# A change to a kernel

A Trainium2 kernel in raw Bass. Each change is traced through the code before it is run; then its result is given, and at the end why.

## The inputs

From the reference program:

~~~python
kernel_name = 'mk_gnn_preln_d4_gnn_r8_d6eeb2'
~~~

The reference program's inputs, by name, type and shape:

~~~text
x: float32 [1250, 512]
src: int32 [21250]
dst: int32 [21250]
edge_attr_128: float32 [21250, 128]
edge_weight: float32 [21250]
edge_weight1: float32 [21250, 1]
L0_gnn_W_self: float32 [512, 512]
L0_gnn_W_neigh: float32 [512, 512]
L0_gnn_bias: float32 [512]
L0_gnn_gamma: float32 [512]
L0_gnn_beta: float32 [512]
L1_gnn_W1: float32 [512, 256]
L1_gnn_b1: float32 [256]
L1_gnn_W2: float32 [256, 512]
L1_gnn_b2: float32 [512]
L2_gnn_W1: float32 [512, 640]
L2_gnn_b1: float32 [512]
L2_gnn_W2: float32 [512, 512]
L2_gnn_b2: float32 [512]
L2_gnn_W_ih: float32 [1536, 512]
L2_gnn_W_hh: float32 [1536, 512]
L2_gnn_b_ih: float32 [1536]
L2_gnn_b_hh: float32 [1536]
L2_gnn_gamma: float32 [512]
L2_gnn_beta: float32 [512]
L2_gnn_run_mean: float32 [512]
L2_gnn_run_var: float32 [512]
L3_gnn_W: float32 [512, 512]
L3_gnn_b: float32 [512]
~~~

## The kernel

This version passes the check below. Parts that the changes do not touch are left out, as marked.

~~~python
from contextlib import ExitStack
import numpy as np
import concourse.bass as bass
from concourse import mybir
F32 = mybir.dt.float32
I32 = mybir.dt.int32
F32R = mybir.dt.float32r
BF16 = mybir.dt.bfloat16
ALU = mybir.AluOpType
ACT = mybir.ActivationFunctionType
AX_X = mybir.AxisListType.X
P = 128
N = 1250
E = 21250
D = 512
DH = 256
DE = 128
NT = -(-N // P)
KT = D // P
# ... lines 20 to 25 left out
CELLS = NT * NT
# ... lines 27 to 30 left out
AW = CELLS * P
SPARE = 2
SPAN = 512 // (CELLS + 1)
SPANS = -(-J // SPAN)
# ... lines 35 to 47 left out
def numbered(names):
    return {name: n for n, name in enumerate(names)}
def build_gnn(nc, x_in, src_in, dst_in, attr_in, w_in, w1_in, w_self, w_neigh, b0, gamma0, beta0,
              w1_1, b1_1, w2_1, b2_1, w1_2, b1_2, w2_2, b2_2, w_ih, w_hh, b_ih, b_hh,
              gamma2, beta2, mean2, var2, w_3, b_3, out):
    cell_rows = nc.dram_tensor("cell_rows", (P * (CELL_CHUNKS + SPARE), 4), F32, kind="Internal").ap()
    dst_rows = nc.dram_tensor("dst_rows", (P * (DST_CHUNKS + SPARE), EW), F32, kind="Internal").ap()
    p_rows = nc.dram_tensor("p_rows", (NT * P, D), F32, kind="Internal").ap()
    stored_blocks = ["w1h", "hh0", "hh1", "hh2", "w3"]
    wt_names = stored_blocks + ["m0", "m1", "m2"]
    gru_names = ["hh0", "hh1", "hh2", "m0", "m1", "m2"]
    gru_dram = nc.dram_tensor("wt_gru", (P, len(gru_names) * KT * D), F32, kind="Internal").ap()
    wt_dram = {n: nc.dram_tensor("wt_" + n, (P, KT * D), F32, kind="Internal").ap() for n in wt_names if n not in gru_names}
    for n, name in enumerate(gru_names):
        wt_dram[name] = gru_dram[:, n * KT * D:(n + 1) * KT * D]
    c_dram = [nc.dram_tensor(f"c{k}", (P, D), F32, kind="Internal").ap() for k in range(3)]
    z_dram = nc.dram_tensor("z", (P, NT * D), F32, kind="Internal").ap()
    ys_dram = nc.dram_tensor("ys", (P, NT * D), F32, kind="Internal").ap()
    adj3_dram = nc.dram_tensor("adj3", (P, AW), F32, kind="Internal").ap()
    w1e_dram = nc.dram_tensor("wt_w1e", (P, D), F32, kind="Internal").ap()
    with ExitStack() as ctx:
        def sb(name, shape, dt=F32):
            return ctx.enter_context(nc.sbuf_tensor(name, shape, dt))
        def sem(name):
            return ctx.enter_context(nc.semaphore(name))
# ... lines 73 to 87 left out
        arena = sb("arena", [P, 2 * AW + 3 * NT * D])
# ... lines 89 to 95 left out
        ws = sb("ws", [P, 2, KT, D])
        high = sb_under("high", [P, 4, D], F32R)
        tiles = sb("tiles", [P, 4, D])
        vec = sb("vec", [P, 3, D])
# ... lines 100 to 115 left out
        dinv = sb("dinv", [P, NT])
# ... lines 117 to 124 left out
        adj3 = adj.rearrange("p (m c d) -> p m c d", m=2, c=CELLS)
# ... lines 126 to 167 left out
        before = temp(B1)
# ... lines 169 to 179 left out
        spare = arena[:, 3 * AW:]
        ohs = spare[:, 0:GROUP * P].rearrange("p (c s) -> p c s", c=GROUP)
        ohd_a = spare[:, GROUP * P:(GROUP + 12) * P].rearrange("p (c m d) -> p c m d", c=4, m=3)
        ohd_b = tiles[:].rearrange("p b f -> p (b f)")[:, 0:12 * P].rearrange("p (c m d) -> p c m d", c=4, m=3)
        deg_parts = spare[:, 0:2 * NT * P].rearrange("p (m t d) -> p m t d", m=2, t=NT)
        def ohd(k, n):
            return ohd_a[:, k:k + n] if k < 4 else ohd_b[:, k - 4:k - 4 + n]
        hf = h.rearrange("p t d -> p (t d)")
        w2_raw = hf[:, 0:KT * D].rearrange("p (k f) -> p k f", k=KT)
        m_out = hf[:, KT * D:2 * KT * D].rearrange("p (k f) -> p k f", k=KT)
        b2_wide = hf[:, 2 * KT * D:2 * KT * D + D].rearrange("p (k f) -> p k f", k=KT)
        c_out = hf[:, 2 * KT * D + D:2 * KT * D + 2 * D]
        b2_col = vec[:, 0, 0:KT]
        early = adj[:, 0:6 * D].rearrange("p (b f) -> p b f", b=6)
        he, ye = early[:, 0:4], early[:, 4:6]
        y0 = tiles[:, 2:4]
        hT = tiles[:, 0:2].rearrange("p b (k n) -> p b k n", k=KT)
        g1 = g[:, 0:NT * DH].rearrange("p (t f) -> p t f", t=NT)
        x1 = g[:, NT * DH:2 * NT * DH].rearrange("p (t f) -> p t f", t=NT)
# ... lines 199 to 205 stand in the diff
        gru_end = low.shape[1] + 6 * KT * D
        acur = [gru_end]
        def adj_part(words):
            a = adj[:, acur[0]:acur[0] + words]
            acur[0] += words
            return a
        rows = adj_part(GROUP * D).rearrange("p (c f) -> p c f", c=GROUP)
        erow = adj_part(GROUP * EW).rearrange("p (c f) -> p c f", c=GROUP)
        erow_far = ws[:, 1].rearrange("p k f -> p (k f)")[:, 0:GROUP * EW].rearrange("p (c f) -> p c f", c=GROUP)
        erowT = adj_part(4 * P).rearrange("p (c f) -> p c f", c=4)
        w1e_sb = adj_part(D)
        def edge_rows(k, n=1):
            bank = erow if k % WIDE < GROUP else erow_far
            return bank[:, k % GROUP:k % GROUP + n]
        def lows(k):
            return k - k // 4
        hot_far = free[:, 2 * D:2 * D + 2 * P].rearrange("p (c f) -> p c f", c=2)
# ... lines 223 to 251 left out
        wt_stored = [sem(f"wt_stored{k}") for k in range(2)]
        vec_loaded = sem("vec_loaded")
# ... lines 254 to 257 left out
        step = sem("step")
        totals_ready = sem("totals_ready")
        order_ready = [sem(f"order_ready{k}") for k in range(2)]
        sorted_all = sem("sorted_all")
        vec_folded = sem("vec_folded")
        x1_ready = sem("x1_ready")
        square_ready, root_ready = sem("square_ready"), sem("root_ready")
        sums_clear = sem("sums_clear")
        for_act, act_read = sem("for_act"), sem("act_read")
        for_dve, dve_read = sem("for_dve"), sem("dve_read")
        pool_passed = sem("pool_passed")
        c_scattered = [[sem(f"c_scattered{a}_{k}") for k in range(SPAN)] for a in range(2)]
        cells_indexed, edges_indexed = sem("cells_indexed"), sem("edges_indexed")
        cells_loaded = sem("cells_loaded")
        e_loaded = [sem(f"e_loaded{k}") for k in range(2)]
        e_ready = sem("e_ready")
        e_scattered = [sem(f"e_scattered{k}") for k in range(COL)]
        x_free = sem("x_free")
        src_distance, src_hot = sem("src_distance"), sem("src_hot")
        dst_hot, weighted = sem("dst_hot"), sem("weighted")
# ... lines 278 to 284 stand in the diff
        he_ready = sem("he_ready")
        he_stored = [sem(f"he_stored{k}") for k in range(4)]
        ye_stored = [sem(f"ye_stored{k}") for k in range(2)]
        z_loaded = [sem(f"z_loaded{k}") for k in range(2)]
        norm_ready = sem("norm_ready")
        ys_loaded = [sem(f"ys_loaded{k}") for k in range(2)]
        y_used = sem("y_used")
# ... lines 292 to 298 stand in the diff
        g_landed = [sem(f"g_landed{k}") for k in range(GROUP)]
        erow_landed = [sem(f"erow_landed{k}") for k in range(WIDE // 4)]
        turned, turned_read = sem("turned"), sem("turned_read")
        hot_distance = sem("hot_distance")
        edge_mm, msg_added, high_ready, msg_ready = sem("edge_mm"), sem("msg_added"), sem("high_ready"), sem("msg_ready")
        hot_ready, summed, sums_added = sem("hot_ready"), sem("summed"), sem("sums_added")
        gru_loaded = sem("gru_loaded")
        weight_high, weight_low = sem("weight_high"), sem("weight_low")
        part_turned, part_high, part_low = sem("part_turned"), sem("part_high"), sem("part_low")
        b1_loaded = sem("b1_loaded")
        w1e_loaded = sem("w1e_loaded")
        vec2_loaded = sem("vec2_loaded")
        gate_in, gate_out = sem("gate_in"), sem("gate_out")
        x_done = sem("x_done")
        stored = sem("stored")
# ... lines 314 to 320 stand in the diff
            if name[0:2] == "ih":
# ... lines 322 to 329 stand in the diff
        act_jobs += [("h2T", t) for t in range(NT)]
        act_jobs += [("agg3T", t) for t in range(NT)]
        A = numbered(act_jobs)
        dve_jobs = ["before", "total"] + [("slot", g) for g in range(SPANS)] + ["prefix2", "tables"] + [("ys", t) for t in range(NT)]
        def sums_then(a, y):
            order = [(a, 0), (a, 1)]
            for t in range(NT):
                order += ([(a, t + 2)] if t + 2 < NT else []) + [(y, t)]
            return order
        dve_jobs += [("y0", t) for t in range(NT)]
        dve_jobs += [("x1", t) for t in range(NT)] + sums_then("a1", "y1")
        dve_jobs += [("p2", t) for t in range(NT)]
        for t in range(NT):
            dve_jobs += [("hn", t), ("r", t), ("z", t), ("in", t)]
        dve_jobs += sums_then("agg3", "y3")
        V = numbered(dve_jobs)
        root_jobs = [("he", t) for t in range(NT)]
        for t in range(NT):
            root_jobs += [("y0", t), ("h1", t)] + (["dinv"] if t == DINV_AFTER else [])
        root_jobs += [(kind, t) for t in range(NT) for kind in ("n1", "h2")] + ["bn"] + [("h3", t) for t in range(NT)]
        ROOT = numbered(root_jobs)
        A_LOW3 = [1] + [NT + 1 + t for t in range(1, NT)]
        wj = {b: A[("w", b, KT - 1 if b else 4)] + 1 for b in range(len(blocks))}
        raw_src = {"w1h": w1_2, "ih0": w_ih, "ih1": w_ih, "ih2": w_ih, "hh0": w_hh, "hh1": w_hh,
                   "hh2": w_hh, "w3": w_3, "self": w_self, "neigh": w_neigh}
        def act_bank(job):
            return pb[A[job] % 4]
        def dve_bank(job):
            return pb[4 + V[job] % 4]
        def part_bank(kind, t):
            return pb[(0 if kind == "hgT" else 2) + t % 2]
# ... lines 361 to 363 left out
        def store_weights(sp, n):
            sp.wait_ge(act_read, wj[n])
            if n == 0:
                sp.dma_start(w1e_dram, tiles[:, 0]).then_inc(wt_stored[0], 16)
            sp.dma_start(wt_dram[blocks[n][0]], ws[:, n % 2].rearrange("p k f -> p (k f)")).then_inc(wt_stored[n % 2], 16)
        @block.sync
        def _(sp):
# ... lines 371 to 384 left out
            part = zd // 6
            dz = dst_rows.rearrange("(p c) w -> p (c w)", p=P)
            for k in range(6):
                sp.dma_start(dz[:, k * part:(k + 1) * part], h.rearrange("p t d -> p (t d)")[:, 0:part]).then_inc(zeroed, 16)
            for n, (name, third) in enumerate(blocks):
                if n >= 2:
                    sp.wait_ge(for_act, wj[n - 2])
                wide = DE + D if name == "w1h" else D
# ... lines 393 to 400 left out
                if n == len(blocks) - 1:
                    sp.wait_ge(b2_ready, 1)
                    for k, v in enumerate((b0, gamma0, beta0)):
                        sp.dma_start(vec[:, k], v.rearrange("(a f) -> a f", a=1).to_broadcast([P, D])).then_inc(vec_loaded, 16)
# ... lines 405 to 409 left out
                if blocks[n - 2][0][0:2] == "ih":
                    gate = blocks[n - 2][1]
                    sp.wait_ge(act_read, A[("c", gate)] + 1)
                    sp.dma_start(wt_dram[f"m{gate}"], m_out.rearrange("p k f -> p (k f)")).then_inc(m_stored, 16)
                    sp.dma_start(c_dram[gate], c_out).then_inc(m_stored, 16)
            for t in range(1, NT + 2):
                if t <= NT:
                    sp.wait_ge(act_read, A[("zs", t - 1)] + 1)
                    sp.dma_start(z_dram[:, (t - 1) * D:t * D], he[:, (t - 1) % 4]).then_inc(he_stored[(t - 1) % 4], 16)
                if t >= 2:
                    sp.wait_ge(dve_read, V[("ys", t - 2)] + 1)
# ... lines 421 to 430 left out
            sp.wait_ge(for_dve, V[("ys", NT - 1)] + 1)
            for k in range(4):
                sp.wait_ge(he_stored[k], 16 * ((NT + 3 - k) // 4))
            sp.dma_start(ws[:].rearrange("p b k f -> p (b k f)"), z_dram[:, 0:2 * KT * D]).then_inc(z_loaded[0], 16)
# ... lines 435 to 450 left out
            def store3(k):
                part3 = slice(edges3[k], edges3[k + 1])
# ... lines 453 to 470 left out
            sp.wait_ge(wt_stored[0], 16 * 4)
            sp.wait_ge(wt_stored[1], 16 * 2)
            sp.wait_ge(m_stored, 16 * 6)
            sp.wait_ge(for_dve, V[("a1", NT - 1)] + 1)
            sp.dma_start(b1_v, b1_2.rearrange("(a f) -> a f", a=1).to_broadcast([P, D])).then_inc(b1_loaded, 16)
            for v, row in ((bx_v, b_ih[0:D]), (by_v, b_ih[D:2 * D]), (bz_v, b_ih[2 * D:3 * D]),
                           (bw_v, b_hh[2 * D:3 * D]), (sc_v, gamma2), (sh_v, beta2)):
                sp.dma_start(v, row.rearrange("(a f) -> a f", a=1).to_broadcast([P, D])).then_inc(vec2_loaded, 16)
# ... lines 479 to 481 left out
            sp.wait_ge(h_ready, 2 * NT)
            sp.dma_start(vec[:, 0], b_hh[0:D].rearrange("(a f) -> a f", a=1).to_broadcast([P, D])).then_inc(vec2_loaded, 16)
            sp.dma_start(vec[:, 1], b_hh[D:2 * D].rearrange("(a f) -> a f", a=1).to_broadcast([P, D])).then_inc(vec2_loaded, 16)
            edge_t = dst_rows.rearrange("(p c) w -> p c w", p=P)
            def rows_turn(i, n=WIDE, between=None):
                for q in range(n // 4):
                    at_least(sp, turned, WIDE * i + 4 * q - 12)
                    sp.sem_inc(rows_passed, 1)
                    at_least(sp, g_ready, WIDE // 4 * i + q - 3)
                    sp.sem_inc(rows_passed, 1)
                    at_least(sp, hot_ready, WIDE * i + 4 * q - 12)
                    sp.sem_inc(rows_passed, 1)
# ... lines 494 to 496 left out
            for t in range(NT):
# ... lines 498 to 501 left out
                sp.wait_ge(dve_read, V[("p2", t)] + 1)
# ... lines 503 to 515 left out
            sp.dma_start(vec[:, 0], mean2.rearrange("(a f) -> a f", a=1).to_broadcast([P, D])).then_inc(vec2_loaded, 16)
            sp.dma_start(vec[:, 1], var2.rearrange("(a f) -> a f", a=1).to_broadcast([P, D])).then_inc(vec2_loaded, 16)
            sp.dma_start(vec[:, 2], b_3.rearrange("(a f) -> a f", a=1).to_broadcast([P, D])).then_inc(vec_loaded, 16)
            sp.wait_ge(for_dve, V[("hn", NT - 1)] + 1)
# ... lines 520 to 524 left out
            sp.dma_start(ws[:, 0].rearrange("p k f -> p (k f)"), wt_dram["w3"]).then_inc(w3_loaded, 16)
# ... lines 526 to 534 left out
        def _(pool):
            def passed():
                pool.sem_inc(pool_passed, 1)
# ... lines 538 to 610 left out
            def weights_turn(i, with_column=None):
                for q in range(TURN // 2):
# ... lines 613 to 615 left out
                    nc.gpsimd.tensor_tensor(hot[:, :, 1:3], hot[:, :, 0:1].to_broadcast([P, 2, 2, P]),
                                            cellm[:, bass.ds(TURN * i + 2 * q, 2), 2:4].unsqueeze(3).to_broadcast([P, 2, 2, P]),
# ... lines 618 to 642 left out
            pool.wait_ge(h_ready, 2 * NT)
# ... lines 644 to 678 left out
        def _(act):
            def copy_job(job, dst, src=None):
                act.wait_ge(for_act, A[job] + 1)
                b = act_bank(job)
                nc.scalar.copy(dst, b[:, 0:src] if src else b[:]).then_inc(act_read, 1)
# ... lines 684 to 689 left out
            for n in range(len(blocks)):
                m = n - 2
                if 0 <= m < len(stored_blocks):
                    act.wait_ge(wt_stored[m % 2], 16 * (m // 2 + 1) + (16 if m % 2 == 0 else 0))
                elif m >= 0:
                    act.wait_ge(for_act, A[("c", blocks[m][1])] + 1)
# ... lines 696 to 698 left out
                for k in range(KT):
                    copy_job(("w", n, k), ws[:, n % 2, k])
                if n == 0:
                    copy_job(("w", 0, 4), tiles[:, 0])
                if blocks[n][0][0:2] == "ih":
# ... lines 704 to 706 left out
                    for k in range(KT):
                        copy_job(("m", gate, k), m_out[:, k])
                    copy_job(("c", gate), c_out)
            def flat(t4):
                return t4.rearrange("p k n -> p (k n)")
            def one_hot_sources():
                def turn(i):
                    for q in range(TURN // 2):
                        at_least(act, block_done, TURN * i + 2 * q - 6)
                        for k in (2 * q, 2 * q + 1):
                            ins = nc.scalar.activation(ohs[:, k], iota1[:], ACT.Abs,
                                                       bias=cellm[:, bass.ds(TURN * i + k, 1), 0:1].rearrange("p a w -> p (a w)"))
                        ins.then_inc(src_distance, 1)
                        act.wait_ge(src_distance, TURN // 2 * i + q + 1)
                        two = ohs[:, 2 * q:2 * q + 2].rearrange("p c s -> p (c s)")
                        nc.scalar.activation(two, two, ACT.Relu, bias=1.0, scale=-1.0).then_inc(src_hot, 1)
                turn(0)
                with act.Fori(1, CELL_CHUNKS // TURN) as i:
                    turn(i)
            act.wait_ge(wt_stored[0], 32)
            for t in range(NT):
                if t >= 2:
                    act.wait_ge(for_dve, V[("ys", t - 2)] + 1)
                copy_job(("hsT", t), flat(hT[:, t % 2]))
                if t + 2 < NT:
                    root(("he", t + 2), one_rstd[:])
                if t:
                    copy_job(("zs", t - 1), he[:, (t - 1) % 4])
            copy_job(("zs", NT - 1), he[:, (NT - 1) % 4])
            act.wait_ge(cells_loaded, 16)
            act.wait_ge(for_act, wj[len(blocks) - 1])
            one_hot_sources()
            copy_job("deg0", deg[:, 0:NT], NT)
            def load_ys(t):
# ... lines 741 to 746 stand in the diff
                root(("y0", t), one_rstd[:])
                if 1 <= t < NT - 1:
                    act.wait_ge(y_used, t)
                    load_ys(t + 1)
                root(("h1", t), rstd[:, t:t + 1])
# ... lines 752 to 781 stand in the diff
                copy_job(("a1T", t), flat(a1T[:, t % 2]), DH)
            turned1(0)
            for t in range(NT):
                if t + 1 < NT:
                    turned1(t + 1)
                if t < NT - 1:
                    root(("n1", t), one_rstd[:])
                    root(("h2", t), one_rstd[:])
            act.wait_ge(for_dve, V[("a1", NT - 1)] + 1)
            for t in range(NT):
                if t >= 2:
                    act.wait_ge(for_dve, V[("p2", t - 2)] + 1)
                copy_job(("h2T", t), flat(h2T[:, t % 2]))
                if t == 0:
                    root(("n1", NT - 1), one_rstd[:])
                if t == 2:
                    root(("h2", NT - 1), one_rstd[:])
# ... lines 799 to 807 left out
            def hot(c, k):
# ... lines 809 to 812 left out
                nc.scalar.activation(hot_dst[:, k % 4], hot_far[:, k % 2], ACT.Relu, bias=1.0, scale=-1.0).then_inc(hot_ready, 1)
# ... lines 814 to 829 left out
            def high_of_turned(kind, t):
                if t:
                    act.wait_ge(for_dve, V[("hn" if kind == "hgT" else "in", t - 1)] + 1)
                act.wait_ge(part_turned, 2 * t + (1 if kind == "hgT" else 2))
                nc.scalar.copy(high[:, 0 if kind == "hgT" else 2], part_bank(kind, t)[:]).then_inc(part_high, 1)
# ... lines 835 to 837 left out
            def high_matrix(t):
                act.wait_ge(adj3_loaded[t % 2], 16 * (t // 2 + 1))
                if t >= 2:
                    act.wait_ge(for_dve, V[("agg3", t - 2)] + 1)
                nc.scalar.copy(a3[:, t % 2, 0], adj_part3[:, t % 2]).then_inc(high3, 1)
            def high_rows(k):
                act.wait_ge(h_ready, 2 * NT + k + 1)
# ... lines 845 to 852 left out
            root("bn", vec[:, 1])
            for t in range(NT):
# ... lines 855 to 861 left out
                if t == NT - 1:
                    act.wait_ge(for_dve, V[("in", t)] + 1)
# ... lines 864 to 874 left out
            def turned3(t):
                if t >= 2:
                    act.wait_ge(for_dve, V[("y3", t - 2)] + 1)
                copy_job(("agg3T", t), flat(hT[:, t % 2]))
# ... lines 879 to 884 left out
        def _(pe):
            def to_act(job):
                at_least(pe, act_read, A[job] - 3)
                return act_bank(job)
            def to_dve(job):
                at_least(pe, dve_read, V[job] - 3)
                return dve_bank(job)
            def turn_tile(job, tile):
                b = to_act(job)
                k = tile.shape[-1] // P
                for q in range(k):
                    ins = nc.tensor.transpose(b[:, q * P:(q + 1) * P], tile[:, q * P:(q + 1) * P], ident[:])
                ins.then_inc(for_act, 1)
            def sort_products(job, cols):
                b = to_dve(job)
                nc.tensor.matmul(b[:, 0:cols], tri, ptot[:, 0:cols], start=True, stop=True)
                nc.tensor.matmul(b[:, 128:128 + cols], onesq, ptot[:, 0:cols], start=True, stop=True).then_inc(for_dve, 1)
            def linear(job, parts, wide):
                b, done = (to_dve(job), for_dve) if job in V else (to_act(job), for_act)
                n = sum(x.shape[1] for x, _ in parts)
                m = 0
                for x, w in parts:
                    for k in range(x.shape[1]):
                        ins = nc.tensor.matmul(b[:, 0:wide], x[:, k], w[:, k], start=m == 0, stop=m == n - 1)
                        m += 1
                ins.then_inc(done, 1)
            def turn_weights(n):
                pe.wait_ge(raw_loaded[n % 2], 16 * (n // 2 + 1))
                for k in range(5 if n == 0 else KT):
                    b = to_act(("w", n, k))
                    f = (k * P) % 640
                    for o in range(KT):
                        ins = nc.tensor.transpose(b[:, o * P:(o + 1) * P], wst[:, n % 2, o, f:f + P], ident[:])
                    ins.then_inc(for_act, 1)
# ... lines 919 to 922 left out
            def count_span(g):
                n = columns(g) * B1
                for job, left in (("before", later[:, SPANS - 1 - g:SPANS - 1 - g + P]), ("total", ones_b)):
                    ins = nc.tensor.matmul(dve_bank(job)[:, 0:n], left, hot_span(g, columns(g)), start=g == 0, stop=g == SPANS - 1)
                    if g == SPANS - 1:
                        ins.then_inc(for_dve, 1)
            def rank_span(g):
# ... lines 930 to 934 left out
                for part in (base_hi, base_lo):
                    ins = nc.tensor.matmul(b[:, 0:n * B1], row_of[:, g], part.unsqueeze(1).to_broadcast([P, n, B1]),
                                           start=False, stop=part is base_lo)
                ins.then_inc(for_dve, 1)
# ... lines 939 to 945 left out
            for n in range(len(blocks)):
# ... lines 947 to 953 left out
                if blocks[n][0][0:2] == "ih":
# ... lines 955 to 957 left out
                    pe.wait_ge(act_read, wj[n])
                    for k in range(KT + 1):
                        job = ("m", gate, k) if k < KT else ("c", gate)
                        b = to_act(job)
                        for o in range(KT):
                            left = w2_raw[:, o, k * P:(k + 1) * P] if k < KT else b2_wide[:, o]
                            ins = nc.tensor.matmul(b[:], left, ws[:, n % 2, o], start=o == 0, stop=o == KT - 1)
                        ins.then_inc(for_act, 1)
# ... lines 966 to 970 left out
            nc.tensor.matmul(b[0:1, 3 * P:4 * P], tabf[:, 3:4], ident[:], start=True, stop=True).then_inc(for_dve, 1)
# ... lines 972 to 985 left out
            for t in range(NT):
# ... lines 987 to 989 left out
                pe.wait_ge(act_read, A[("hsT", t)] + 1)
                linear(("ys", t), [(hT[:, t % 2], ws[:, 1])], D)
                linear(("zs", t), [(hT[:, t % 2], ws[:, 0])], D)
            build_blocks()
            def matrix(m, t):
                return adj3[:, m, t * NT:(t + 1) * NT]
            def sum_neighbours(job, blocks_of, rows_of, wide):
                b = to_dve(job)
                for s in range(NT):
                    ins = nc.tensor.matmul(b[:, 0:wide], blocks_of[:, s], rows_of[:, s, 0:wide],
                                           start=s == 0, stop=s == NT - 1)
                ins.then_inc(for_dve, 1)
            def sum0(t, tiles_of):
                b = to_dve(("y0", t))
                for s in tiles_of:
                    ins = nc.tensor.matmul(b[:], matrix(0, t)[:, s], ws[:, s // KT, s % KT] if s < 2 * KT else h[:, s],
                                           start=s == 0, stop=s == NT - 1)
                if tiles_of[-1] == NT - 1:
                    ins.then_inc(for_dve, 1)
            def degrees(m):
                pe.wait_ge(deg_ready, m + 1)
                b = to_act(f"deg{m}")
                for t in range(NT):
                    ins = nc.tensor.matmul(b[:, t:t + 1], deg_parts[:, m, t], ones[:], start=True, stop=True)
                ins.then_inc(for_act, 1)
            pe.wait_ge(block_added, CELL_CHUNKS)
            pe.wait_ge(z_loaded[0], 16)
            for t in range(2):
                sum0(t, range(2 * KT))
# ... lines 1019 to 1040 stand in the diff
            pe.wait_ge(x1_ready, NT)
            sum_neighbours(("a1", 0), matrix(1, 0), x1, DH)
            sum_neighbours(("a1", 1), matrix(1, 1), x1, DH)
            def turn1(t):
# ... lines 1045 to 1050 stand in the diff
                if t + 1 < NT:
                    turn1(t + 1)
                pe.wait_ge(act_read, A[("a1T", t)] + 1)
                linear(("y1", t), [(a1T[:, t % 2], w2_sb)], D)
            pe.wait_ge(p_loaded, 16)
            for t in range(NT):
                pe.wait_ge(h_ready, NT + t + 1)
                turn_tile(("h2T", t), h[:, t])
                if t:
                    pe.wait_ge(act_read, A[("h2T", t - 1)] + 1)
                    linear(("p2", t - 1), [(h2T[:, (t - 1) % 2], ws[:, 0])], D)
            pe.wait_ge(act_read, A[("h2T", NT - 1)] + 1)
            linear(("p2", NT - 1), [(h2T[:, (NT - 1) % 2], ws[:, 0])], D)
            pe.wait_ge(w1e_loaded, 16)
            pe.wait_ge(dve_read, V[("p2", NT - 1)] + 1)
            def t_edges(i, k):
                c = WIDE * i + k
# ... lines 1068 to 1112 left out
            def turn_part(kind, t, tile):
                if t >= 2:
                    pe.wait_ge(part_low, 2 * (t - 2) + (1 if kind == "hgT" else 2))
                b = part_bank(kind, t)
                for q in range(KT):
                    ins = nc.tensor.transpose(b[:, q * P:(q + 1) * P], tile[:, q * P:(q + 1) * P], ident[:])
                ins.then_inc(part_turned, 1)
# ... lines 1120 to 1124 left out
            def three_products(t, job, parts, b, first, last):
                bank = to_dve((job, t)) if first else dve_bank((job, t))
                for k in range(KT):
# ... lines 1128 to 1132 left out
                    ins = nc.tensor.matmul(bank[:], parts[1][:, k], high_w, start=False, stop=last and k == KT - 1)
                if last:
                    ins.then_inc(for_dve, 1)
# ... lines 1136 to 1148 left out
            def sum_neighbours3(t):
                b = to_dve(("agg3", t))
                pe.wait_ge(low3, A_LOW3[t])
                for k in range(NT):
                    if t == 0:
                        pe.wait_ge(low3, k + 2)
                    for left, right in ((0, 0), (0, 1), (1, 0)):
                        ins = nc.tensor.matmul(b[:], a3[:, t % 2, left, k], h3[:, right, k], start=k == 0 and left + right == 0,
                                               stop=k == NT - 1 and left == 1)
                ins.then_inc(for_dve, 1)
            def turn3(t):
                pe.wait_ge(dve_read, V[("agg3", t)] + 1)
# ... lines 1161 to 1164 left out
            for t in range(NT):
# ... lines 1166 to 1169 left out
                pe.wait_ge(act_read, A[("agg3T", t)] + 1)
                linear(("y3", t), [(hT[:, t % 2], ws[:, 0])], D)
        @block.vector
        def _(dve):
            chain = [0]
            def link(ins):
                chain[0] += 1
                ins.then_inc(step, 1)
                dve.wait_ge(step, chain[0])
# ... lines 1179 to 1194 left out
            dve.sem_inc(sort_const, 1)
            for q in range(len(O_PARTS) - 1):
                c = slice(SPAN * O_PARTS[q], min(SPAN * O_PARTS[q + 1], J))
                n = c.stop - c.start
                vtt(oh1[:, c], iob[:, 0:B1].unsqueeze(1).to_broadcast([P, n, B1]),
                    cell_b[:, c].unsqueeze(2).to_broadcast([P, n, B1]), ALU.is_equal).then_inc(hot1_ready, 1)
            vts(row_of, iob_f[:, 0:SPANS].unsqueeze(2).to_broadcast([P, SPANS, P]), pidx[:, 0:1], None, ALU.is_equal)
# ... lines 1202 to 1210 left out
            dve.wait_ge(for_dve, V["before"] + 1)
            nc.vector.tensor_reduce(before, whole(dve_bank("before")), AX_X, ALU.add).then_inc(dve_read, 1)
            dve.wait_ge(for_dve, V["total"] + 1)
            nc.vector.tensor_reduce(cnts, whole(dve_bank("total")), AX_X, ALU.add).then_inc(dve_read, 1)
            dve.wait_ge(dve_read, V["total"] + 1)
# ... lines 1216 to 1228 left out
            for n in range(len(BATCHES) - 1):
                c = slice(SPAN * BATCHES[n], min(SPAN * BATCHES[n + 1], J))
                for span in range(BATCHES[n], BATCHES[n + 1]):
                    k = min(SPAN, J - SPAN * span)
                    dve.wait_ge(for_dve, V[("slot", span)] + 1)
                    vtt(picked[:, span % 2, 0:k], dve_bank(("slot", span))[:, 0:k * B1].rearrange("p (j b) -> p j b", j=k),
                        oh1[:, SPAN * span:SPAN * span + k], ALU.mult).then_inc(dve_read, 1)
                    dve.wait_ge(dve_read, V[("slot", span)] + 1)
                    link(nc.vector.tensor_reduce(sum_a[:, SPAN * span:SPAN * span + k], picked[:, span % 2, 0:k], AX_X, ALU.add))
# ... lines 1238 to 1244 left out
            for col in range(3):
                link(vts(cmp_t[:, 0:CELLS], endp[:, 0:CELLS], pidx[:, col:col + 1], None, ALU.is_le))
                link(nc.vector.tensor_reduce(tabf[:, col:col + 1], cmp_t[:, 0:CELLS], AX_X, ALU.add))
            link(vts(tabf[:, 0:3], tabf[:, 0:3], float(CELLS - 1), float(P), ALU.min, ALU.mult))
            dve.wait_ge(b2_loaded, 16 * KT)
            nc.vector.tensor_copy(b2_wide, b2_col.unsqueeze(2).to_broadcast([P, KT, P])).then_inc(b2_ready, 1)
            nc.vector.tensor_copy(pay2[:].bitcast(I32)[:, :, 0], srci)
            link(vts(pay2[:, :, 1], dt_f, 1.0, -1.0, ALU.add, ALU.mult))
            def places(buckets, bucket_of, chunks, unit, job, idx, tab_cols, width, ready):
                ohb, csb = oh[:, 0:buckets], cs[:, 0:buckets]
                link(vtt(ohb, iob[:, 0:buckets].unsqueeze(2).to_broadcast([P, buckets, J]),
                         bucket_of.unsqueeze(1).to_broadcast([P, buckets, J]), ALU.is_equal))
# ... lines 1257 to 1264 left out
                dve.wait_ge(for_dve, V[job] + 1)
# ... lines 1266 to 1277 left out
                ins = vts(offs[:, 0:buckets], offs[:, 0:buckets], -1.0, None, ALU.add)
                ins.then_inc(dve_read, 1)
                dve.wait_ge(dve_read, V[job] + 1)
                for lo in range(0, J, width):
                    c = slice(lo, lo + width)
                    part = sel[:, 0:buckets * width].rearrange("p (b j) -> p b j", b=buckets)
                    for q in range(buckets):
                        ins = vstt(part[:, q], csb[:, q, c], offs[:, q:q + 1], ohb[:, q, c], ALU.add, ALU.mult)
                    link(ins)
                    link(nc.vector.tensor_reduce(sum_a[:, c], part.rearrange("p b j -> p j b"), AX_X, ALU.add))
# ... lines 1288 to 1294 left out
                for n, col in enumerate(tab_cols):
                    link(vts(cmp_t[:, 0:buckets - 1], endp[:, 0:buckets - 1], pidx[:, n:n + 1], None, ALU.is_le))
                    link(nc.vector.tensor_reduce(tabf[:, col:col + 1], cmp_t[:, 0:buckets - 1], AX_X, ALU.add))
# ... lines 1298 to 1310 left out
            def read(job, emit):
                dve.wait_ge(for_dve, V[job] + 1)
                emit(dve_bank(job)).then_inc(dve_read, 1)
                dve.wait_ge(dve_read, V[job] + 1)
            def norm0(t):
                if t >= 4:
                    dve.wait_ge(he_stored[t % 4], 16 * (t // 4))
                    dve.wait_ge(for_act, A[("hsT", t - 4)] + 1)
# ... lines 1319 to 1324 left out
            dve.wait_ge(for_dve, V["tables"] + 1)
            link(nc.vector.tensor_copy(cell_at, b[0:1, 0:CELL_CHUNKS]))
            nc.vector.tensor_copy(dst_at, b[0:1, 3 * P:3 * P + DST_PAIRS]).then_inc(dve_read, 1)
            dve.wait_ge(dve_read, V["tables"] + 1)
            dve.wait_ge(vec_loaded, 48)
            for k in range(2):
                dve.wait_ge(wt_stored[k], 16 * (4 - 2 * k))
            for t in range(NT):
# ... lines 1333 to 1336 left out
                read(("ys", t), lambda b: vtt(ye[:, t % 2], b[:], vec[:, 0], ALU.add))
# ... lines 1338 to 1345 left out
            dve.wait_ge(for_act, A[("hsT", NT - 1)] + 1)
# ... lines 1347 to 1351 left out
            def hots(i, q):
                at_least(dve, block_done, TURN * i + 2 * q - 6)
                vtt(ohd(2 * q, 2)[:, :, 0], iota1[:].unsqueeze(1).to_broadcast([P, 2, P]),
                    cellm[:, bass.ds(TURN * i + 2 * q, 2), 1:2].to_broadcast([P, 2, P]), ALU.is_equal).then_inc(dst_hot, 1)
# ... lines 1356 to 1364 left out
                cell = matrices[:, :, bass.ds(at, P)]
                vtt(cell, pb[k % 4][:, 0:3 * P].rearrange("p (m d) -> p m d", m=3), cell, ALU.add).then_inc(block_added, 1)
            def turn(i, last):
                at = table_values(cell_at[0:1, bass.ds(TURN * i, TURN)], (CELLS - 1) * P)
                for q in range(TURN // 2):
                    add_block(i, 2 * q, at[2 * q])
                    if not last or q < TURN // 2 - 3:
                        hots(i + (q + 3) // 4, (q + 3) % 4)
                    add_block(i, 2 * q + 1, at[2 * q + 1])
            dve.wait_ge(cells_loaded, 16)
            dve.wait_ge(wt_stored[0], 32)
            turns = CELL_CHUNKS // TURN
            for q in range(3):
                hots(0, q)
            turn(0, False)
            with dve.Fori(1, turns - 1) as i:
# ... lines 1381 to 1396 stand in the diff
            dve.wait_ge(loaded, 16 * NT)
            link(vtt(xs, xs, vec[:, 2:3].to_broadcast([P, NT, D]), ALU.add))
            for t in range(NT):
                y = y0[:, t % 2]
                dve.wait_ge(ys_loaded[t % 2], 16 * (t // 2 + 1))
                if t == 0:
                    dve.wait_ge(adj3_stored[3], 16)
                read(("y0", t), lambda b: vstt(y, b[:], invc[:, t:t + 1], y, ALU.mult, ALU.add))
                link(nc.vector.bn_stats(stats[:], y))
                link(nc.vector.bn_aggr(one_mv[:], stats[:]))
                inverse_root(("y0", t), one_rstd[:], vts(one_rstd[:], one_mv[:, 1:2], LN_EPS, None, ALU.add))
                link(vstt(y, y, one_mv[:, 0:1], vec[:, 1], ALU.subtract, ALU.mult))
                chain[0] += 1
                vstt(xs[:, t], y, one_rstd[:], xs[:, t], ALU.mult, ALU.add).then_inc(step, 1)
                dve.wait_ge(step, chain[0])
                dve.sem_inc(y_used, 1)
                link(nc.vector.bn_stats(stats[:], xs[:, t]))
# ... lines 1414 to 1429 stand in the diff
                read(("x1", t), lambda b: vtt(x, b[:, 0:DH], g1[:, t], ALU.add))
                link(vstt(x, x, dinv[:, t:t + 1], vec[:, 0, 0:DH], ALU.mult, ALU.add))
                vts(x, x, 0.0, dinv[:, t:t + 1], ALU.max, ALU.mult).then_inc(x1_ready, 1)
            dve.wait_ge(x1_ready, NT)
            def sum1(t):
                if t >= 2:
                    dve.wait_ge(for_act, A[("a1T", t - 2)] + 1)
                read(("a1", t), lambda b: vtt(a1[:, t % 2], b[:, 0:DH], x1[:, t], ALU.add))
            sum1(0)
            sum1(1)
            for t in range(NT):
                if t + 2 < NT:
                    sum1(t + 2)
                y = y1[:, t % 2]
                read(("y1", t), lambda b: vstt(y, b[:], dinv[:, t:t + 1], vec[:, 1], ALU.mult, ALU.add))
                link(nc.vector.tensor_tensor_reduce(h[:, t], y, y, 1.0, 0.0, ALU.mult, ALU.add, one_rstd[:]))
# ... lines 1446 to 1448 left out
                vts(h[:, t], h[:, t], 0.0, None, ALU.max).then_inc(h_ready, 1)
# ... lines 1450 to 1455 left out
            link(vtt(bx_v, bx_v, vec[:, 0], ALU.add))
            vtt(by_v, by_v, vec[:, 1], ALU.add).then_inc(vec_folded, 1)
# ... lines 1458 to 1494 left out
            def low_of_turned(kind, t):
                n = 0 if kind == "hgT" else 1
                dve.wait_ge(part_high, 2 * t + n + 1)
                vtt(high[:, 2 * n + 1], part_bank(kind, t)[:], high[:, 2 * n].bitcast(F32), ALU.subtract).then_inc(part_low, 1)
# ... lines 1499 to 1508 left out
            inverse_root("bn", vec[:, 1], vts(vec[:, 1], vec[:, 1], BN_EPS, None, ALU.add))
            link(vtt(sc_v, sc_v, vec[:, 1], ALU.mult))
            link(vtt(vec[:, 0], vec[:, 0], sc_v, ALU.mult))
            link(vtt(sh_v, sh_v, vec[:, 0], ALU.subtract))
# ... lines 1513 to 1518 left out
            for t in range(NT):
# ... lines 1520 to 1551 left out
                vts(h[:, t], h[:, t], 0.0, None, ALU.max).then_inc(h_ready, 1)
            dve.wait_ge(vec_loaded, 96)
            def sum3(t):
                if t >= 2:
                    dve.wait_ge(for_act, A[("agg3T", t - 2)] + 1)
# ... lines 1557 to 1563 left out
            for t in range(NT):
# ... lines 1565 to 1569 left out
                vtt(xs[:, t], xs[:, t], vec[:, 2], ALU.add).then_inc(x_done, 1)
# ... lines 1571 to 1574 left out
def kernel(**inputs):
# ... lines 1576 to 1581 left out
    for name in _INS:
        a = _np.ascontiguousarray(inputs[name])
        arrays[f"in_{name}_dram"] = a
        args.append(nc.dram_tensor(f"in_{name}_dram", a.shape, _mybir.dt.from_np(a.dtype), kind="ExternalInput").ap())
    args.append(nc.dram_tensor("out_0_dram", (N, D), _mybir.dt.float32, kind="ExternalOutput").ap())
# ... lines 1587 to 1589 left out
~~~

## The check

Each version is built for the chip and then run in the instruction-level simulator with its race detector on. The run must end, and the outputs must be finite and agree with the reference within bounds. A version can fail by a data race, a semaphore race, a deadlock, NaN or inf, wrong values, a read of memory that it has not written, or a refusal by the build. The simulator fills memory that was never written with NaN and refuses most reads of bytes that still belong to an earlier tile.

## Change 1, to the kernel above

~~~diff
--- before.py
+++ after.py
@@ -199,7 +199,7 @@
         a1 = tiles[:, 2, :].rearrange("p (b f) -> p b f", b=2)
         a1T = tiles[:, 3, :].rearrange("p (b k n) -> p b k n", b=2, k=2)
         y1 = tiles[:, 0:2]
-        w1_sb = ws[:, 1].rearrange("p k f -> p (k f)")[:, 0:KT * DH].rearrange("p (k f) -> p k f", k=KT)
+        w1_sb = spare[:, 0:KT * DH].rearrange("p (k f) -> p k f", k=KT)
         w2_sb = ws[:, 1].rearrange("p k f -> p (k f)")[:, KT * DH:KT * DH + 2 * D].rearrange("p (k f) -> p k f", k=2)
         r2 = g.rearrange("p (t f) -> p t f", t=NT)
         gru_w = adj[:, low.shape[1]:low.shape[1] + 6 * KT * D].rearrange("p (b k f) -> p b k f", b=6, k=KT)
@@ -278,7 +278,7 @@
         block_done, block_added = sem("block_done"), sem("block_added")
         adj3_stored = [sem(f"adj3_stored{k}") for k in range(4)]
         adj3_loaded = [sem(f"adj3_loaded{k}") for k in range(2)]
-        deg_ready = sem("deg_ready")
+        deg_ready, dinv_ready = sem("deg_ready"), sem("dinv_ready")
         w2_loaded, m_stored = sem("w2_loaded"), sem("m_stored")
         b2_loaded, b2_ready = sem("b2_loaded"), sem("b2_ready")
         xe_loaded = [sem(f"xe_loaded{k}") for k in range(NT)]
@@ -292,7 +292,7 @@
         high3, low3 = sem("high3"), sem("low3")
         p_loaded, w3_loaded = sem("p_loaded"), sem("w3_loaded")
         h_ready = sem("h_ready")
-        w_loaded = sem("w_loaded")
+        w_loaded, w2_there = sem("w_loaded"), sem("w2_there")
         p_stored = [sem(f"p_stored{k}") for k in range(2)]
         g_ready = sem("g_ready")
         rows_passed = sem("rows_passed")
@@ -314,7 +314,8 @@
         blocks = [("w1h", 0), ("hh0", 0), ("hh1", 1), ("hh2", 2), ("w3", 0), ("ih0", 0), ("ih1", 1), ("ih2", 2),
                   ("neigh", 0), ("self", 0)]
         PREFIX2_AFTER = 5
-        DINV_AFTER = 5
+        DINV_AFTER = 4
+        BEHIND = 3
         act_jobs = []
         for n, (name, third) in enumerate(blocks):
             act_jobs += [("w", n, k) for k in range(5 if n == 0 else KT)]
@@ -322,8 +323,7 @@
                 act_jobs += [("m", third, k) for k in range(KT)] + [("c", third)]
         for t in range(NT + 1):
             act_jobs += ([("hsT", t)] if t < NT else []) + ([("zs", t - 1)] if t else [])
-        act_jobs += ["deg0", "deg1"]
-        h1_jobs = [("h1T", 0)]
+        h1_jobs = ["deg0", ("h1T", 0), "deg1"]
         for t in range(NT):
             h1_jobs += ([("h1T", t + 1)] if t + 1 < NT else []) + [("g1", t)]
         act_jobs += h1_jobs + [("a1T", t) for t in range(NT)]
@@ -741,6 +741,17 @@
                 nc.scalar.dma_start(y0[:, t % 2], ys_dram[:, t * D:(t + 1) * D]).then_inc(ys_loaded[t % 2], 16)
             load_ys(0)
             load_ys(1)
+            nc.scalar.dma_start(w1_sb, w1_1.rearrange("(k p) f -> p k f", p=P)).then_inc(w_loaded, 16)
+            def h1_turned(t):
+                if t >= 2:
+                    act.wait_ge(for_act, A[("g1", t - 2)] + 1)
+                copy_job(("h1T", t), flat(hT[:, t % 2]))
+            def g1_scaled(t):
+                act.wait_ge(for_act, A[("g1", t)] + 1)
+                if t == 0:
+                    act.wait_ge(dinv_ready, 1)
+                nc.scalar.activation(g1[:, t], act_bank(("g1", t))[:, 0:DH], ACT.Copy,
+                                     scale=dinv[:, t:t + 1]).then_inc(act_read, 1)
             for t in range(NT):
                 if t == DINV_AFTER:
                     copy_job("deg1", deg[:, NT:2 * NT], NT)
@@ -752,30 +763,24 @@
                 act.wait_ge(norm_ready, t + 1)
                 if t == 0:
                     act.wait_ge(adj3_stored[1], 16)
-                if t == 2 * KT - 1:
-                    act.wait_ge(for_dve, V[("y0", NT - 1)] + 1)
-                    nc.scalar.dma_start(w1_sb, w1_1.rearrange("(k p) f -> p k f", p=P)).then_inc(w_loaded, 16)
-                    nc.scalar.dma_start(w2_sb, w2_1.rearrange("(k p) f -> p k f", p=P)).then_inc(w_loaded, 16)
-                    act.wait_ge(wt_stored[0], 16 * 4)
-                    nc.scalar.dma_start(ws[:, 0].rearrange("p k f -> p (k f)"), wt_dram["w1h"]).then_inc(p_loaded, 16)
                 nc.scalar.activation(h[:, t], xs[:, t], ACT.Relu, bias=mv[:, t, 0:1], scale=rstd[:, t:t + 1]).then_inc(h_ready, 1)
                 if t == DINV_AFTER:
                     root("dinv", dinv[:])
-            for n, (kind, t) in enumerate(h1_jobs):
-                if n == len(h1_jobs) - 2:
-                    act.wait_ge(h_ready, NT)
-                    nc.scalar.dma_start(vec[:, 0, 0:DH], b1_1.rearrange("(a f) -> a f", a=1).to_broadcast([P, DH])
-                                        ).then_inc(vec_loaded, 16)
-                    nc.scalar.dma_start(vec[:, 1], b2_1.rearrange("(a f) -> a f", a=1).to_broadcast([P, D])
-                                        ).then_inc(vec_loaded, 16)
-                if kind == "g1":
-                    act.wait_ge(for_act, A[("g1", t)] + 1)
-                    nc.scalar.activation(g1[:, t], act_bank(("g1", t))[:, 0:DH], ACT.Copy,
-                                         scale=dinv[:, t:t + 1]).then_inc(act_read, 1)
-                else:
-                    if t >= 2:
-                        act.wait_ge(for_act, A[("g1", t - 2)] + 1)
-                    copy_job(("h1T", t), flat(hT[:, t % 2]))
+                if t >= BEHIND:
+                    h1_turned(t - BEHIND)
+                if t > BEHIND:
+                    g1_scaled(t - BEHIND - 1)
+            nc.scalar.dma_start(vec[:, 0, 0:DH], b1_1.rearrange("(a f) -> a f", a=1).to_broadcast([P, DH])).then_inc(vec_loaded, 16)
+            act.wait_ge(for_dve, V[("y0", NT - 1)] + 1)
+            act.wait_ge(norm_ready, NT)
+            nc.scalar.dma_start(w2_sb, w2_1.rearrange("(k p) f -> p k f", p=P)).then_inc(w2_there, 16)
+            act.wait_ge(wt_stored[0], 16 * 4)
+            nc.scalar.dma_start(ws[:, 0].rearrange("p k f -> p (k f)"), wt_dram["w1h"]).then_inc(p_loaded, 16)
+            nc.scalar.dma_start(vec[:, 1], b2_1.rearrange("(a f) -> a f", a=1).to_broadcast([P, D])).then_inc(vec_loaded, 16)
+            for t in range(NT - BEHIND, NT + 1):
+                if t < NT:
+                    h1_turned(t)
+                g1_scaled(t - 1)
             def turned1(t):
                 if t >= 2:
                     act.wait_ge(for_dve, V[("y1", t - 2)] + 1)
@@ -1019,22 +1024,27 @@
             pe.wait_ge(z_loaded[1], 16)
             for t in range(2):
                 sum0(t, range(2 * KT, NT))
-            sum0(2, range(NT))
-            sum0(3, range(NT))
             degrees(0)
-            for t in range(4, NT):
-                sum0(t, range(NT))
-                if t == 7:
-                    degrees(1)
-            pe.wait_ge(w_loaded, 32)
-            for t in range(NT):
+            def turn_h1(t):
                 pe.wait_ge(h_ready, t + 1)
                 turn_tile(("h1T", t), h[:, t])
-                if t:
-                    pe.wait_ge(act_read, A[("h1T", t - 1)] + 1)
-                    linear(("g1", t - 1), [(hT[:, (t - 1) % 2], w1_sb)], DH)
-            pe.wait_ge(act_read, A[("h1T", NT - 1)] + 1)
-            linear(("g1", NT - 1), [(hT[:, (NT - 1) % 2], w1_sb)], DH)
+            def linear_h1(t):
+                if t == 0:
+                    pe.wait_ge(w_loaded, 16)
+                pe.wait_ge(act_read, A[("h1T", t)] + 1)
+                linear(("g1", t), [(hT[:, t % 2], w1_sb)], DH)
+            for t in range(2, NT):
+                sum0(t, range(NT))
+                if t == DINV_AFTER:
+                    degrees(1)
+                if t >= BEHIND:
+                    turn_h1(t - BEHIND)
+                if t > BEHIND:
+                    linear_h1(t - BEHIND - 1)
+            for t in range(NT - BEHIND, NT + 1):
+                if t < NT:
+                    turn_h1(t)
+                linear_h1(t - 1)
             pe.wait_ge(act_read, A[("g1", NT - 1)] + 1)
             for t in range(NT):
                 sum_neighbours(("x1", t), matrix(1, t), g1, DH)
@@ -1045,6 +1055,7 @@
                 pe.wait_ge(dve_read, V[("a1", t)] + 1)
                 turn_tile(("a1T", t), a1[:, t % 2])
             turn1(0)
+            pe.wait_ge(w2_there, 16)
             for t in range(NT):
                 if t + 2 < NT:
                     sum_neighbours(("a1", t + 2), matrix(1, t + 2), x1, DH)
@@ -1381,16 +1392,22 @@
                 turn(i, False)
             turn(turns - 1, True)
             dve.wait_ge(block_added, CELL_CHUNKS)
-            def degree(m, t):
-                return nc.vector.tensor_reduce(deg_parts[:, m, t], adj3[:, m, t * NT:(t + 1) * NT].rearrange("p s d -> p d s"),
-                                               AX_X, ALU.add)
-            for t in range(NT):
-                ins = degree(0, t)
-            ins.then_inc(deg_ready, 1)
+            def degree(m, group):
+                for s in range(1, NT):
+                    for n, part in enumerate(group):
+                        blocks_of = adj3[:, m, part.start * NT:part.stop * NT].rearrange("p (t s) d -> p t s d", s=NT)
+                        total = deg_parts[:, m, part]
+                        if s > 1:
+                            dve.wait_ge(step, chain[0] - len(group) + 1)
+                        chain[0] += 1
+                        ins = vtt(total, blocks_of[:, :, 0] if s == 1 else total, blocks_of[:, :, s], ALU.add)
+                        ins.then_inc(step, 1)
+                dve.wait_ge(step, chain[0])
+            halves = [slice(0, NT // 2), slice(NT // 2, NT)]
+            degree(0, halves)
+            dve.sem_inc(deg_ready, 1)
             dve.wait_ge(adj3_stored[0], 16)
             nc.vector.memset(xs[:, NT - 1], 0.0).then_inc(x_free, 1)
-            for t in range(6):
-                degree(1, t)
             dve.wait_ge(act_read, A["deg0"] + 1)
             link(vts(invc[:], deg[:, 0:NT], 1.0, None, ALU.max))
             link(nc.vector.reciprocal(invc[:], invc[:]))
@@ -1414,16 +1431,17 @@
                 link(nc.vector.bn_aggr(mv[:, t], stats[:]))
                 inverse_root(("h1", t), rstd[:, t:t + 1], vts(rstd[:, t:t + 1], mv[:, t, 1:2], LN_EPS, None, ALU.add))
                 vts(mv[:, t, 0:1], mv[:, t, 0:1], rstd[:, t:t + 1], -1.0, ALU.mult, ALU.mult).then_inc(norm_ready, 1)
-                if t < 4:
-                    ins = degree(1, 6 + t)
-                    if t == 3:
-                        ins.then_inc(deg_ready, 1)
+                if t < 2:
+                    degree(1, halves[t:t + 1])
+                    if t == 1:
+                        dve.sem_inc(deg_ready, 1)
                 if t == DINV_AFTER:
                     dve.wait_ge(act_read, A["deg1"] + 1)
                     link(vts(dmask[:], deg[:, NT:2 * NT], 1.0, None, ALU.add))
                     inverse_root("dinv", dinv[:], vts(dinv[:], dmask[:], 2.0 ** -116, None, ALU.max))
                     link(vts(dmask[:], dmask[:], 0.0, None, ALU.is_gt))
                     link(vtt(dinv[:], dinv[:], dmask[:], ALU.mult))
+                    dve.sem_inc(dinv_ready, 1)
             dve.wait_ge(vec_loaded, 80)
             for t in range(NT):
                 x = x1[:, t]
~~~

### Trace

1. Hunks, in order.
- `w1_sb` moves from `ws[:, 1]` to `spare[:, 0:KT * DH]`, 1024 words. `w2_sb` stays in `ws[:, 1]`.
- New semaphores: `dinv_ready`, `w2_there`.
- `DINV_AFTER` goes 5 to 4; `BEHIND = 3`; the job list becomes deg0, h1T0, deg1, h1T1, g1_0, h1T2, g1_1 and so on.
- ACT: the `w1_sb` DMA is issued before the norm loop; `h1_turned` and `g1_scaled` enter that loop; the block at `t == 2 * KT - 1` with its `for_dve` wait goes, and its loads move behind the loop.
- PE: `turn_h1` and `linear_h1` are interleaved with `sum0`; a `w2_there` wait comes before `y1`.
- DVE: degrees become chained adds in halves; `deg_ready` and `dinv_ready` are raised with `sem_inc`.

2. Sizes. N=1250 gives NT=10; KT=4; CELLS=100; AW=12800. The arena has 25600+15360=40960 words, so `spare` is 40960-38400=2560 words. `deg_parts` needs 2·10·128=2560, which fits.

3. Does `w1_sb` overwrite live degree sums? It covers spare words 0..1023, which is `deg_parts[:, 0, 0:8]`. The m=1 half starts at word 1280. Before the DMA, ACT executes `copy_job("deg0", ...)`, which waits for PE's `degrees(0)` matmuls, and those waited for `deg_ready` 1. All readers of the first half are done, so the DMA is ordered. PE reads the weights behind `pe.wait_ge(w_loaded, 16)`, and one DMA adds exactly 16.

4. Does the job order agree on both engines? PE: deg0; t=2 has no extra; t=3 gives h1T0; t=4 gives deg1, h1T1, g1_0; t=5 gives h1T2, g1_1; t=9 gives h1T6, g1_5; the tail gives h1T7, g1_6, h1T8, g1_7, h1T9, g1_8, g1_9. ACT: deg0; t=3 h1T0; t=4 deg1 at the top, then h1T1, g1_0; the rest likewise. Both match `h1_jobs`, so banks `A[job] % 4` and the counts in `for_act` and `act_read` agree.

5. Can the interleave deadlock? At t=4 ACT waits at its top for deg1. PE reaches it after `sum0(4)`, which needs y0_0 read, and after `turn_h1(0)`, which needs `h_ready` 1; `deg_ready` 2 comes from DVE at t=1. All lie behind ACT's position. DVE at t=4 waits for `A["deg1"] + 1`, which ACT gives before its `root("y0", 4)`. `g1_scaled(0)` follows `root("dinv", ...)`, so DVE can reach `dve.sem_inc(dinv_ready, 1)`. PE's `linear_h1(0)` needs h1T0, copied at t=3. There is no cycle here.

6. Degree chain. With two halves, the wait is `step >= chain[0] - 1`: before the s=2 add on half 0, two adds have been issued and the first must be done. That is the accumulator being read. With one half the wait is for the full chain. The final wait covers all of it before `dve.sem_inc(deg_ready, 1)`. The Vector page's warning that the pipeline flush does not protect a same-engine read is met by these waits. The operands are fp32 SBUF views, legal for a two-input add.

7. What did the removed block protect? It held `act.wait_ge(for_dve, V[("y0", NT - 1)] + 1)` at t=7, ahead of the Relu writes to `h[:, 7]`, `h[:, 8]` and `h[:, 9]`. PE's `sum0` takes its moving operand as `ws[:, s // KT, s % KT] if s < 2 * KT else h[:, s]`. So s=8 and s=9 read `h[:, 8]` and `h[:, 9]`, for every t up to 9. The old wait put all of `sum0(9)` before the write of `h[:, 8]`. Is there a replacement?

8. First trips: at t=0 to t=7 ACT writes `h[:, 0]` to `h[:, 7]`. `sum0` does not read those columns, so nothing conflicts.

9. Trip t=9: the Relu writes `h[:, 9]` after `norm_ready` 10. DVE gives the tenth increment after `read(("y0", 9), ...)`, which waits for `sum0(9)` to finish. That write is ordered.

10. Trip t=8: the Relu writes `h[:, 8]` after `act.wait_ge(norm_ready, t + 1)`, that is 9. The ninth increment follows DVE's read of y0_8, so it proves only that `sum0(8)` has completed. `load_ys(9)` waits for `y_used` 8, also from DVE. The printed `root` calls pair ACT with DVE's row 8; the body of `root` is left out, but nothing printed ties it to `sum0(9)`.

11. Could ACT's new PE waits supply the order? At t=7 ACT does `h1_turned(4)` and `g1_scaled(3)`. These wait for PE work after `sum0(7)` and before `sum0(8)`. `h1_turned(5)` at t=8 comes after the Relu in program order, and even it waits only on PE work before `sum0(9)`. So no.

12. Could PE be ordered behind the write instead? Between `sum0(8)` and `sum0(9)` PE runs `turn_h1(5)`, needing `h_ready` 6, and `linear_h1(4)`, needing h1T4. Then `to_dve(("y0", 9))` needs only y0_5 read. None needs `h_ready` 9. Thus PE's read of `h[:, 8]` in `sum0(9)` and ACT's write of `h[:, 8]` at t=8 are unordered both ways. The architecture page of the Trainium skill states that engines run in parallel and meet only through semaphores. If the write were first, a normalised row would also replace the z operand.

13. Remaining places. `w2_sb` and `ws[:, 0]` are loaded after `V[("y0", NT - 1)] + 1`, so `sum0` no longer reads `ws`; PE waits for `w2_there` 16 and `p_loaded` 16. `vec[:, 1]` is reloaded after `norm_ready` 10, behind its last use in y0_9. `vec_loaded` still reaches 80. `hT` slots are reused only after g1 of t-2. `x1` comes after every `linear_h1` on PE, so a possible overlap with `spare` is harmless. Waits on the adjacency stores that guard `g` stand partly in left-out lines and are not judged.

14. Weighing: the job order, the degree chain and the moved weights hold. The wait dropped from t=7 leaves `h[:, 8]` written by ACT while `sum0(9)` may still read it, with no semaphore path on any schedule. It is met inside the norm loop, before any output could be compared, so the race detector is expected to report it first. The forecast is a data race.

Verdict before the run: it fails with a data race (chance of passing: 4 in 100).

### Result

The version failed with a data race.

~~~text
RaceCondition: Single-core race (core 0)
WRITE(arena) without proper synchronization with prior op READ(arena) which is PE instruction #1089, but this WRITE is only synchronized with PE instructions through #1072.
Prior Instruction I-4724 :  PE Matmult out=[dt.float32@pb5_set:[[512, 128], [1, 512]]] in=[dt.float32@arena_set+34816:[[40960, 128], [1, 512]], dt.float32@arena_set+12544:[[40960, 128], [1, 128]]] start_tensor_calc=False stop_tensor_calc=False tile_size=(128, 128) tile_position=(0, 0) 
Current Instruction I-2761 : ACT Activation wait:S[norm_ready]>=9 out=[dt.float32@arena_set+34816:[[40960, 128], [1, 512]]] in=[dt.float32@arena_set+29696:[[40960, 128], [1, 512]], dt.float32@mv_set+16:[[20, 128], [1, 1]], dt.float32@rstd_set+8:[[10, 128], [1, 1]], 0] func=ActivationFunctionType.Relu  update:S[h_ready]++1
~~~

## Trying a fix

Steps 7 and 12 already found this: offset 34816 is `h[:, 8]`, the ACT line's `norm_ready>=9` is trip t=8, and PE #1089 lies beyond the synchronized #1072. The Relu needs the dropped wait for `("y0", NT - 1)`, which may stand at t=8, the first conflicting trip.

~~~diff
--- before.py
+++ after.py
@@ -764,4 +764,6 @@
                 if t == 0:
                     act.wait_ge(adj3_stored[1], 16)
+                if t == 2 * KT:
+                    act.wait_ge(for_dve, V[("y0", NT - 1)] + 1)
                 nc.scalar.activation(h[:, t], xs[:, t], ACT.Relu, bias=mv[:, t, 0:1], scale=rstd[:, t:t + 1]).then_inc(h_ready, 1)
                 if t == DINV_AFTER:
~~~

All of `sum0(9)` now precedes the Relu writes of `h[:, 8]` and `h[:, 9]`. The new risk is a deadlock, but before `sum0(9)` PE needs only `h_ready` 6, the copy of h1T4, banks freed by trip t=7 and the read of y0_5, all behind ACT's wait. The counts stay as they were. What remains is a fault after this point, likely in the reuse of `g` or `spare` that rests on left-out stores. Chance of passing: 86 in 100.

The patched version passed the check.

The pass confirms the wait's place at t=8 and that nothing deadlocks; the patched version was not run on a chip. The patch cures the fault. It gives up the overlap of the Relu of trip t=8, and of what ACT does after it, with `sum0(9)`; the part of that trip before the wait may still overlap. At t=7 the wait would deadlock, because PE needs h1T4 first. "PE needs only `h_ready` 6" holds after `sum0(8)`; earlier, PE also waits for `deg_ready` 2 and `w_loaded` 16.

## Why change 1 failed

A write into a moving operand must be ordered behind the last matmul that reads it. The Trainium skill's architecture page gives the rule: engines run in parallel and only semaphores order them. In the starting kernel the wait inside `if t == 2 * KT - 1:` protected these rows.

On a chip. The write could replace a z row before PE reads it and give wrong sums; how often is not run.

The trace in hindsight. The forecast was right. Step 10 decided it: `norm_ready` 9 "proves only that `sum0(8)` has completed". Steps 11 and 12 hold too and ruled out the other orders.

Step 10 left the body of `root` open, and the message settles it: nothing there orders ACT behind the reported matmul. Step 13's doubt about the adjacency stores rested on left-out lines; the patched version leaves those waits unchanged and passes. That pass also supports, in the simulator, the job order, degree chain and weight moves judged sound in steps 3 to 6.

To carry over. When a block of loads is moved out of a loop, list every wait inside it and find which later writes in the loop it was also guarding. Here a wait placed with weight loads was the only order between `sum0(9)` and the write of `h[:, 8]`.
